# A change to a kernel

A Trainium2 kernel in raw Bass. Each change is traced through the code before it is run; then its result is given, and at the end why.

## The inputs

The reference program's inputs, by name, type and shape:

~~~text
x: float32 [4, 1024, 256]
ctx_1024: float32 [4, 77, 256]
g_xattn: float32 [1]
g_ffn: float32 [1]
L0_xattn_Wq: float32 [256, 256]
L0_xattn_Wk: float32 [256, 256]
L0_xattn_Wv: float32 [256, 256]
L0_xattn_Wo: float32 [256, 256]
L0_xattn_bq: float32 [256]
L0_xattn_bk: float32 [256]
L0_xattn_bv: float32 [256]
L0_xattn_bo: float32 [256]
L0_ffn_Wg: float32 [256, 8]
L0_ffn_W1: float32 [8, 256, 512]
L0_ffn_W2: float32 [8, 512, 256]
~~~

## The kernel

This version passes the check below. Parts that the changes do not touch are left out, as marked.

~~~python
from contextlib import ExitStack
import numpy as np
import concourse.bass as bass
from concourse import mybir
F32 = mybir.dt.float32
F32R = mybir.dt.float32r
BF16 = mybir.dt.bfloat16
I32 = mybir.dt.int32
ALU = mybir.AluOpType
ACT = mybir.ActivationFunctionType
AX = mybir.AxisListType
P = 128
B, S, D = 4, 1024, 256
KEYS = 77
HEADS, DH = 16, 16
E, H = 8, 512
EPS = 1e-5
LOW = -3e38
N = B * S
NT = N // P
DC = D // P
HC = H // P
UNITS = 2 * NT
UH = HEADS // 2
UC = UH * KEYS
QH = UH // 2
QC = QH * KEYS
KC = -(-UC // P)
UPAD = KC * P
WIN = 3
VW = DH + 1
HEAD0 = [min(P * i // KEYS, UH - WIN) for i in range(KC)]
GT = 2
NG = NT // GT
GPB = NG // B
CHOICES = 2
NJ = (CHOICES * N + E * (P - 1)) // P
NJE = NJ + NJ % 2
NC = NT * CHOICES
XBUF = 5
XG = 9
TP = 8
RL = 4
HW = 512
# ... lines 45 to 65 left out
def build(nc, x, ctx_in, g_xattn, g_ffn, wq, wk, wv, wo, bq, bk, bv, bo, wg, w1, w2, consts, out):
    _, at = constants()
    x1_dram = nc.dram_tensor("x1_scratch", (N, D), F32).ap()
    xn2_dram = nc.dram_tensor("xn2_scratch", (N, D), F32).ap()
    y_dram = nc.dram_tensor("y_scratch", (CHOICES * N + NJ * P, D), F32).ap()
# ... lines 71 to 76 left out
    with ctx:
        def sem(name):
            return ctx.enter_context(nc.semaphore(name))
        def place(stack, name, shape, dt=F32):
            return stack.enter_context(nc.sbuf_tensor(name, shape, dt))
        cst = place(ctx, "cst", [P, at["iota"][0]])
        C = lambda name: cst[:, at[name][0]:at[name][1]]
# ... lines 84 to 86 left out
        gates = place(ctx, "gates", [P, 2])
        tg = place(ctx, "tg", [P, 2])
# ... lines 89 to 100 left out
        EW = DC * H
# ... lines 102 to 161 left out
        with ExitStack() as r:
            PART = NT // 2
# ... lines 164 to 186 left out
        with ExitStack() as m:
# ... lines 188 to 199 left out
            CT = 4
        YW = CT * CHOICES * D
        y_in = [w[:, i * YW:(i + 1) * YW].bitcast(F32).rearrange("p (t k d) -> p t k d", k=CHOICES, d=D)
                for w in (w1hi, w1lo) for i in range(E * EW // YW)]
        pair = [ctx.enter_context(nc.psum_tensor(f"pair{i}", [P, 2, HW], F32)) for i in range(4)]
        bank = [pair[i // 2][:, i % 2, :] for i in range(8)]
# ... lines 206 to 208 left out
        d_const, d_ctx, d_wk, d_wv, d_wq, d_wo, d_bk, d_bq, d_bv, d_bo, d_gate = (
            sem("d_" + n) for n in ("const", "ctx", "wk", "wv", "wq", "wo", "bk", "bq", "bv", "bo", "gate"))
# ... lines 211 to 216 left out
        p_init, p_xb, p_wlo = (sem("p_" + n) for n in ("init", "xb", "wlo"))
        p_kblock, p_klo, p_wqo, v_bo, v_bvw, v_ctxT, t_bo, a_wq, a_wo = (
            sem(n) for n in ("p_kblock", "p_klo", "p_wqo", "v_bo", "v_bvw", "v_ctxT", "t_bo", "a_wq", "a_wo"))
        p_own, p_nr1, p_nr2, p_xnT, p_q = (sem("p_" + n) for n in ("own", "nr1", "nr2", "xnT", "q"))
        a_xn, a_xn2, a_xnTf, a_qf = (sem("a_" + n) for n in ("xn", "xn2", "xnTf", "qf"))
        v_bn1, v_bn2, v_max, v_recip, v_ones = (sem("v_" + n) for n in ("bn1", "bn2", "max", "recip", "ones"))
        t_ctx, t_k, t_v = (sem("t_" + n) for n in ("ctx", "k", "v"))
        t_xnT, t_q, t_score, t_probT, t_pv, t_attnT, t_wo, t_xn2T, t_logit = (
            sem("t_" + n) for n in ("xnT", "q", "score", "probT", "pv", "attnT", "wo", "xn2T", "logit"))
        a_tanh, a_ctxT, a_kT, a_khi = (sem("a_" + n) for n in ("tanh", "ctxT", "kT", "khi"))
        a_xnT, a_q, a_exp, a_probT, a_attnT, a_xn2T, a_whi = (
            sem("a_" + n) for n in ("xnT", "q", "exp", "probT", "attnT", "xn2T", "whi"))
        v_init, v_kblock, v_klo, v_vals, v_var1, v_sub, v_attn, v_attnT = (
            sem("v_" + n) for n in ("init", "kblock", "klo", "vals", "var1", "sub", "attn", "attnT"))
# ... lines 231 to 234 left out
        d_cst2 = sem("d_cst2")
        t_rank, t_list = sem("t_rank"), sem("t_list")
        d_x1all = sem("d_x1all")
        d_xg = [sem(f"d_xg{i}") for i in range(XG)]
        d_ys = [sem(f"d_ys{i}") for i in range(2)]
        d_yin = [sem(f"d_yin{i}") for i in range(NT // CT)]
        d_out = sem("d_out")
        t_xgT, t_h, t_hT, t_y = (sem("t_" + n) for n in ("xgT", "h", "hT", "y"))
        a_xgT, a_relu, a_hT, a_y = (sem("a_" + n) for n in ("xgT", "relu", "hT", "y"))
        v_xgT, v_hsq, v_hT, v_out = (sem("v_" + n) for n in ("xgT", "hsq", "hT", "out"))
        SLOTS = range(-9, UNITS + 14)
        UB = UNITS // B
        def tile_at(s, lag):
            t, odd = divmod(s - lag, 2)
            return t if not odd and 0 <= t < NT else None
        def group_at(s, lead):
            g, off = divmod(s + lead, 2 * GT)
            return g if not off and 0 <= g < NG else None
        attnT_tile = lambda s: tile_at(s, 3)
        wo_tile = lambda s: tile_at(s, 4)
        norm2_stats = lambda s: tile_at(s, 5)
        norm2_apply = lambda s: tile_at(s, 6)
        xn2T_tile = lambda s: tile_at(s, 7)
        logit_tile = lambda s: tile_at(s, 8)
        norm1_stats = lambda s: group_at(s, 9)
        norm1_apply = lambda s: group_at(s, 8)
        xnT_group = lambda s: group_at(s, 7)
        q_group = lambda s: group_at(s, 5)
        count_group = lambda s: group_at(s, -14)
        def value_step(s):
            for b in range(B):
                at_slots = [-9, -6, -5, -2, -1] if b == 0 else [UB * b - k for k in (15, 11, 7, 4, 3)]
                if s in at_slots:
                    return b * KC + at_slots.index(s)
        def key_step(s):
            for b in range(B):
                for c in range(DC):
                    if s == (c - 5 if b == 0 else UB * b - 12 + 4 * c):
                        return b, c
        def key_split(s):
            step = key_step(s)
            if step and step[0] == 0:
                return step
            step = key_step(s - 1)
            return step if step and step[0] else None
        def weight_piece(s):
            return s // 8 if s % 8 == 2 and 0 <= s // 8 < E else None
        def unit(u):
            return u if 0 <= u < UNITS else None
        def shared_steps(s):
            steps = (("xn2T", xn2T_tile(s)), ("logit", logit_tile(s)), ("count", count_group(s)),
                     ("attnT", attnT_tile(s)), ("wo", wo_tile(s)), ("xnT", xnT_group(s)), ("q", q_group(s)), ("value", value_step(s)))
            return [step for step in steps if step[1] is not None]
# ... lines 288 to 294 left out
        def route_plan(s):
            plan = []
            for lag, names in ((11, first_steps), (12, second_steps[:4]), (13, second_steps[4:]),
                               (14, [None, None] + place_steps), (17, rank_steps)):
                g = group_at(s, -lag)
                if g is not None:
                    plan += [name and (name, g) for name in names]
            return plan
        route_order = [step for s in SLOTS for step in route_plan(s) if step]
        routed_at = {step: n + 2 for n, step in enumerate(route_order)}
        ROUTED = 1 + len(route_order)
        x1_stores = [GT * len(range(i, NG, XBUF)) for i in range(XBUF)]
        def part_of(w, e):
            return w[:, e * EW:(e + 1) * EW]
        def key_block(b, c):
            return (kT[:, c, b * KEYS:(b + 1) * KEYS].unsqueeze(1).broadcast_to([P, UH, KEYS]),
                    C("kmask").unsqueeze(2).broadcast_to([P, UH, KEYS]))
        def ctx_copies(c):
            return (ctxT[:, c, :, :].rearrange("p b (r k) -> p b r k", k=KEYS),
                    bank[c][:, 0:B * KEYS].rearrange("p (b k) -> p b k", k=KEYS).unsqueeze(2).broadcast_to([P, B, 3, KEYS]))
        block = ctx.enter_context(nc.Block())
        @block.sync
        def _(sp):
            sp.dma_start(cst[:, :], consts[:, 0:at["iota"][0]]).then_inc(d_const, 16)
            sp.dma_start(wk_sb[:, :, :], wk.rearrange("(c p) n -> p c n", p=P)).then_inc(d_wk, 16)
            def load_x(g):
                if g >= XBUF:
                    sp.wait_ge(d_x1[g % XBUF], 16 * GT * (g // XBUF))
                    sp.wait_ge(a_xn2, GT * (g - XBUF + 1))
                sp.dma_start(xs[g % XBUF][:, :, :], x_rows[:, GT * g:GT * g + GT, :]).then_inc(d_x[g % XBUF], 16)
            load_x(0)
            sp.dma_start(wq_sb[:, :, :], wq.rearrange("(c p) n -> p c n", p=P)).then_inc(d_wq, 16)
            load_x(1)
            sp.dma_start(wo_sb[:, :, :], wo.rearrange("(c p) n -> p c n", p=P)).then_inc(d_wo, 16)
            sp.dma_start(wg_sb[:, :, :], wg.rearrange("(c p) n -> p c n", p=P)).then_inc(d_wo, 16)
            for g in range(2, XBUF):
                load_x(g)
            def load_w1(k):
                if k >= 2:
                    sp.wait_ge(p_wlo, k - 1)
                sp.dma_start(raw[k % 2][:, :].rearrange("p (c n) -> p c n", c=DC),
                             w1[k].rearrange("(c p) n -> p c n", p=P)).then_inc(d_raw[k % 2], 16)
            load_w1(0)
            load_w1(1)
            for s in SLOTS:
# ... lines 340 to 343 left out
                if t is not None:
                    sp.wait_ge(v_x1, t + 1)
                    sp.dma_start(x1_rows[:, t, :], xs[t // GT % XBUF][:, t % GT, :]).then_inc(d_x1[t // GT % XBUF], 16)
                t = norm2_apply(s)
                if t is not None:
                    sp.wait_ge(a_xn2, t + 1)
                    sp.dma_start(xn2_dram[t * P:(t + 1) * P, :], xn2[:, :]).then_inc(d_xn2, 16)
                    if t % GT == GT - 1 and t // GT + XBUF < NG:
                        load_x(t // GT + XBUF)
            def load_w2(k):
                if k >= 4:
                    sp.wait_ge(p_w2lo, k - 3)
                sp.dma_start(raw2[k % 4][:, :].rearrange("p (c n) -> p c n", c=HC),
                             w2[k].rearrange("(c p) n -> p c n", p=P)).then_inc(d_raw2[k % 4], 16)
            sp.wait_ge(p_wlo, E)
            for k in range(2):
                load_w2(k)
            sp.wait_ge(v_logit, NT)
            sp.wait_ge(d_xn2, 16 * NT)
            for i in range(XBUF):
                sp.wait_ge(d_x1[i], 16 * x1_stores[i])
            sp.dma_start(cst2[:, :], consts[:, at["iota"][0]:]).then_inc(d_cst2, 16)
            for k in range(2, E):
                load_w2(k)
            sp.wait_ge(p_w2lo, E)
            sp.wait_ge(v_places, 1)
            sp.dma_start(x1_all[:, :, :], x1_rows).then_inc(d_x1all, 16)
            for i in range(2):
                sp.wait_ge(d_ys[i], 16 * len(range(i, NJ, 2)))
            for c in range(NT // CT):
                sp.dma_start(y_in[c], y_rows[:, c * CT:(c + 1) * CT, :, :]).then_inc(d_yin[c], 16)
            for c in range(NT // CT):
                sp.wait_ge(v_out, c + 1)
                sp.dma_start(out_rows[:, c * CT:(c + 1) * CT, :], x1_all[:, c * CT:(c + 1) * CT, :]).then_inc(d_out, 16)
            sp.wait_ge(d_out, 16 * (NT // CT))
        @block.gpsimd
        def _(pool):
            pool.memset(ones[:, :], 1.0).then_inc(p_init, 1)
            pool.memset(half[:, :], -0.5).then_inc(p_init, 1)
            pool.memset(vals[:, :, :, :, :], 0.0).then_inc(p_init, 1)
            for c in range(DC):
                pool.dma_start(bk_sb[:, c:c + 1], bk[c * P:(c + 1) * P].unsqueeze(1)).then_inc(d_bk, 16)
            for c in range(DC):
                pool.dma_start(bq_sb[:, c:c + 1], bq[c * P:(c + 1) * P].unsqueeze(1)).then_inc(d_bq, 16)
            for c in range(DC):
                pool.dma_start(bv_sb[:, c:c + 1], bv[c * P:(c + 1) * P].unsqueeze(1)).then_inc(d_bv, 16)
            pool.dma_start(bo_sb[:, :], bo.partition_broadcast(P)).then_inc(d_bo, 16)
            pool.wait_ge(a_wq, 1)
            pool.tensor_tensor(wqlo[:, :, :], wq_sb[:, :, :], wqhi[:, :, :].bitcast(F32), ALU.subtract).then_inc(p_wqo, 1)
            pool.wait_ge(a_wo, 1)
            pool.tensor_tensor(wolo[:, :, :], wo_sb[:, :, :], wohi[:, :, :].bitcast(F32), ALU.subtract).then_inc(p_wqo, 1)
            pool.wait_ge(p_init, 2)
            own = [0]
            def link(ins):
                own[0] += 1
                ins.then_inc(p_own, 1)
                pool.wait_ge(p_own, own[0])
            def scales(mv, ve, rs, nm, nr, done):
                pool.tensor_scalar(nm, mv[:, :, 0], -1.0, None, ALU.mult)
                link(pool.tensor_scalar(ve, mv[:, :, 1], EPS, None, ALU.add))
                link(pool.tensor_tensor(rs, ve, half[:, 0:ve.shape[1]], ALU.pow))
                pool.tensor_tensor(nr, nm, rs, ALU.mult).then_inc(done, 1)
            for s in SLOTS:
                t = norm2_stats(s)
# ... lines 408 to 417 left out
                if g is not None:
                    pool.wait_ge(a_xn, g + 1)
                    pool.wait_ge(v_bo, 1)
                    bo_b = bo_sb[:, :].unsqueeze(1).broadcast_to([P, GT, D])
                    pool.tensor_tensor(xs[g % XBUF][:, :, :], xs[g % XBUF][:, :, :], bo_b, ALU.add).then_inc(p_xb, 1)
                step = key_split(s)
                if step and step[0]:
                    b, c = step
                    n = DC * (b - 1) + c
                    pool.wait_ge(v_klo, DC)
                    pool.wait_ge(a_khi, DC + n + 1)
                    pool.tensor_tensor(klo[b % 2][:, c, :], kblock[:, :, :].rearrange("p h k -> p (h k)"),
                                       khi[b % 2][:, c, :].bitcast(F32), ALU.subtract).then_inc(p_klo, 1)
                step = key_step(s)
                if step and step[0]:
                    b, c = step
                    pool.wait_ge(p_klo, DC * (b - 1) + c)
                    pool.wait_ge(v_klo, DC)
                    pool.tensor_tensor(kblock[:, :, :], *key_block(b, c), ALU.mult).then_inc(p_kblock, 1)
                g = xnT_group(s - 1)
                if g is not None:
                    pool.wait_ge(a_xnT, g + 1)
                    pool.tensor_tensor(xnTlo[:, :, :], xnT[:, :, :], xnThi[:, :, :].bitcast(F32),
                                       ALU.subtract).then_inc(p_xnT, 1)
                g = q_group(s - 1)
                if g is not None:
                    pool.wait_ge(a_q, g + 1)
                    pool.tensor_tensor(qTlo[g % 2][:, :, :], qT[:, :, :], qThi[g % 2][:, :, :].bitcast(F32),
                                       ALU.subtract).then_inc(p_q, 1)
                k = weight_piece(s)
                if k is not None:
                    pool.wait_ge(a_whi, k + 1)
                    pool.tensor_tensor(part_of(w1lo, k), raw[k % 2][:, :], part_of(w1hi, k).bitcast(F32),
                                       ALU.subtract).then_inc(p_wlo, 1)
            pool.wait_ge(v_logit, NT)
            pool.wait_ge(d_xn2, 16 * NT)
            for i in range(XBUF):
                pool.wait_ge(d_x1[i], 16 * x1_stores[i])
            for k in range(E):
                pool.wait_ge(a_w2hi, k + 1)
                pool.tensor_tensor(part_of(w2lo, k), raw2[k % 4][:, :], part_of(w2hi, k).bitcast(F32),
                                   ALU.subtract).then_inc(p_w2lo, 1)
            pool.wait_ge(v_gather, 1)
            def gather(j):
                if j >= XG:
                    pool.wait_ge(t_xgT, j - XG + 1)
                pool.indirect_dma_start(xg[j % XG][:, :], None, xn2_dram[:, :],
                                        bass.IndirectOffsetOnAxis(ap=gather_at[:, j:j + 1], axis=0)).then_inc(d_xg[j % XG], 16)
# ... lines 466 to 472 left out
                pool.indirect_dma_start(y_dram[:, :], bass.IndirectOffsetOnAxis(ap=scatter_at[:, j:j + 1], axis=0),
                                        y_sb[j % 2][:, :], None).then_inc(d_ys[j % 2], 16)
        @block.scalar
        def _(act):
            act.dma_start(ctx_sb[:, :, :], ctx_in.rearrange("b k d -> k b d")).then_inc(d_ctx, 16)
            act.dma_start(wv_sb[:, :, :], wv.rearrange("(c p) n -> p c n", p=P)).then_inc(d_wv, 16)
            act.dma_start(gates[:, 0:1], g_xattn.partition_broadcast(P)).then_inc(d_gate, 16)
            act.dma_start(gates[:, 1:2], g_ffn.partition_broadcast(P)).then_inc(d_gate, 16)
            act.wait_ge(t_ctx, 1)
            act.activation(*ctx_copies(0), ACT.Copy).then_inc(a_ctxT, 1)
            act.wait_ge(d_wq, 16)
            act.activation(wqhi[:, :, :], wq_sb[:, :, :], ACT.Copy).then_inc(a_wq, 1)
            act.wait_ge(d_bk, 16 * DC)
            for c in range(DC):
                act.wait_ge(t_k, c + 1)
                act.activation(kT[:, c, :], bank[2 + c][:, 0:B * KEYS], ACT.Identity,
                               bias=bk_sb[:, c:c + 1]).then_inc(a_kT, 1)
            act.wait_ge(d_wo, 32)
            act.activation(wohi[:, :, :], wo_sb[:, :, :], ACT.Copy).then_inc(a_wo, 1)
            act.wait_ge(d_gate, 32)
            act.activation(tg[:, :], gates[:, :], ACT.Tanh).then_inc(a_tanh, 1)
            act.wait_ge(d_bq, 16 * DC)
            for s in SLOTS:
                u = unit(s - 1)
                if u is not None:
                    if u >= 2:
                        act.wait_ge(t_pv, u - 1)
                    act.wait_ge(t_probT, 2 * u + 1)
                    act.activation(probT[u % 2][:, 0:3, :].rearrange("p c n -> p (c n)"), t_bank[0][:, 0:3 * P],
                                   ACT.Copy).then_inc(a_probT, 1)
                    act.wait_ge(t_probT, 2 * u + 2)
                    act.activation(probT[u % 2][:, 3:KC, :].rearrange("p c n -> p (c n)"), t_bank[1][:, 0:(KC - 3) * P],
                                   ACT.Copy).then_inc(a_probT, 1)
                g = xnT_group(s - 1)
                if g is not None:
                    act.wait_ge(a_xnTf, g + 1)
                    act.wait_ge(t_q, g)
                    act.activation(xnThi[:, :, :], xnT[:, :, :], ACT.Copy).then_inc(a_xnT, 1)
                g = q_group(s - 1)
                if g is not None:
                    act.wait_ge(a_qf, g + 1)
                    if g >= 2:
                        act.wait_ge(t_score, 2 * GT * (g - 1))
                    act.activation(qThi[g % 2][:, :, :], qT[:, :, :], ACT.Copy).then_inc(a_q, 1)
                t = norm2_apply(s)
                if t is not None:
# ... lines 519 to 521 left out
                    act.activation(xn2[:, :], xs[t // GT % XBUF][:, t % GT, :], ACT.Identity,
                                   bias=nr2[:, 0:1], scale=rs2[:, 0:1]).then_inc(a_xn2, 1)
                t = xn2T_tile(s)
                if t is not None:
                    act.wait_ge(t_xn2T, t + 1)
                    act.wait_ge(t_logit, t)
                    act.activation(xn2T[:, :, :], shared_place["xn2T", t][:, 0:D].rearrange("p (c n) -> p c n", n=P),
                                   ACT.Copy).then_inc(a_xn2T, 1)
                u = unit(s + 1)
                if u is not None:
                    act.wait_ge(v_sub, u + 1)
                    act.activation(prob[u % 2][:, 0:UC], prob[u % 2][:, 0:UC], ACT.Exp,
                                   scale=DH ** -0.5).then_inc(a_exp, 1)
                t = attnT_tile(s)
                if t is not None:
                    act.wait_ge(t_attnT, t + 1)
                    act.wait_ge(t_wo, t)
                    act.activation(attnThi[:, :, :], shared_place["attnT", t][:, 0:D].rearrange("p (c n) -> p c n", n=P),
                                   ACT.Copy).then_inc(a_attnT, 1)
                g = xnT_group(s)
                if g is not None:
                    act.wait_ge(t_xnT, g + 1)
                    act.wait_ge(p_xnT, g)
                    act.activation(xnT[:, :, :].rearrange("p c n -> p (c n)"), shared_place["xnT", g],
                                   ACT.Copy).then_inc(a_xnTf, 1)
                g = q_group(s)
                if g is not None:
                    act.wait_ge(t_q, g + 1)
                    act.wait_ge(p_q, g)
                    for c in range(DC):
                        ins = act.activation(qT[:, c, :], shared_place["q", g][:, c * GT * P:(c + 1) * GT * P],
                                             ACT.Identity, bias=bq_sb[:, c:c + 1])
                    ins.then_inc(a_qf, 1)
                g = norm1_apply(s)
                if g is not None:
# ... lines 557 to 559 left out
                    for i in range(GT):
                        ins = act.activation(xn[:, i, :], xs[g % XBUF][:, i, :], ACT.Identity,
                                             bias=nr1[:, i:i + 1], scale=rs1[:, i:i + 1])
                    ins.then_inc(a_xn, 1)
                step = key_split(s)
                if step:
                    b, c = step
                    n = DC * b + c
                    if b:
                        act.wait_ge(p_kblock, n - DC + 1)
                    else:
                        act.wait_ge(v_kblock, n + 1)
                    act.activation(khi[b % 2][:, c, :], kblock[:, :, :].rearrange("p h k -> p (h k)"),
                                   ACT.Copy).then_inc(a_khi, 1)
                k = weight_piece(s)
                if k is not None:
                    act.wait_ge(d_raw[k % 2], 16 * (k // 2 + 1))
                    act.activation(part_of(w1hi, k), raw[k % 2][:, :], ACT.Copy).then_inc(a_whi, 1)
            for k in range(E):
                act.wait_ge(d_raw2[k % 4], 16 * (k // 4 + 1))
                act.activation(part_of(w2hi, k), raw2[k % 4][:, :], ACT.Copy).then_inc(a_w2hi, 1)
            def store_y(j):
                act.wait_ge(t_y, j + 1)
                if j >= 2:
                    act.wait_ge(d_ys[j % 2], 16 * (j // 2))
                act.activation(y_sb[j % 2][:, :], bank[6 + j % 2][:, 0:D], ACT.Copy).then_inc(a_y, 1)
            for j in range(-3, NJ + 1):
                if j == 3:
# ... lines 588 to 591 left out
                if 0 <= j < NJ:
# ... lines 593 to 595 left out
                    act.activation(hThi[j % 2][:, :, :].rearrange("p c n -> p (c n)"), bank[2 + j % 2][:, :],
                                   ACT.Copy).then_inc(a_hT, 1)
                if j + 3 < NJ:
                    i = j + 3
# ... lines 600 to 602 left out
                    act.activation(xgThi[i % 2][:, :, :].rearrange("p c n -> p (c n)"), bank[4 + i % 2][:, 0:D],
                                   ACT.Copy).then_inc(a_xgT, 1)
                if 0 <= j + 2 < NJ:
                    i = j + 2
                    act.wait_ge(t_h, i + 1)
                    act.wait_ge(v_hsq, i)
                    act.activation(hrelu[:, :], bank[i % 2][:, :], ACT.Relu).then_inc(a_relu, 1)
            store_y(NJ - 1)
        @block.tensor
        def _(pe):
            def three_pass(dst, hi_l, lo_l, hi_r, lo_r, n):
                passes = [(l, r) for l, r in ((hi_l, hi_r), (hi_l, lo_r), (lo_l, hi_r))]
                for k in range(n):
                    for i, (l, r) in enumerate(passes):
                        mm = pe.matmul(dst, l(k), r(k), start=(k == 0 and i == 0), stop=(k == n - 1 and i == 2))
                return mm
# ... lines 619 to 624 left out
                mm.then_inc(t_ctx, 1)
            pe.wait_ge(d_wk, 16)
            pe.wait_ge(a_ctxT, 1)
            pe.wait_ge(v_ctxT, 1)
            for c in range(DC):
                for d in range(DC):
                    mm = pe.matmul(bank[2 + c][:, 0:B * KEYS], wk_sb[:, d, c * P:(c + 1) * P],
                                   ctxT[:, d, :, 0:KEYS], start=(d == 0), stop=(d == DC - 1))
                mm.then_inc(t_k, 1)
            pe.wait_ge(v_bvw, 1)
            pe.wait_ge(d_wo, 32)
            for d in range(DC):
                mm = pe.matmul(bank[6][:, 0:D], bv_wide[:, d, :], wo_sb[:, d, :], start=(d == 0), stop=(d == DC - 1))
            mm.then_inc(t_bo, 1)
            pe.wait_ge(v_bo, 1)
            pe.wait_ge(d_wv, 16)
            shared_n = [0]
            def take_shared():
                if shared_n[0] >= 2:
                    what, n = shared_order[shared_n[0] - 2]
                    if what == "count":
                        pe.wait_ge(v_route, routed_at[f"count{GT - 1}", n])
                    else:
                        pe.wait_ge(drained_by[what], n + 1)
                shared_n[0] += 1
            for s in SLOTS:
                u = unit(s + 2)
# ... lines 652 to 697 left out
                if u is not None:
# ... lines 699 to 701 left out
                    if u % UB == 0:
                        pe.wait_ge(v_vals, (b + 1) * KC)
                        pe.wait_ge(v_ones, 1)
                    for i in range(KC):
                        mm = pe.matmul(v_bank[:, 0:UH * VW], probT[u % 2][:, i, :], vals[:, b, c, i, :],
# ... lines 707 to 716 left out
                if t is not None:
                    take_shared()
                    pe.wait_ge(v_attnT, t + 1)
                    pe.wait_ge(p_wqo, 2)
                    mm = three_pass(shared_place["wo", t][:, 0:D], lambda k: attnThi[:, k, :], lambda k: attnTlo[:, k, :],
                                    lambda k: wohi[:, k, :], lambda k: wolo[:, k, :], DC)
# ... lines 723 to 733 left out
                if g is not None:
                    take_shared()
                    pe.wait_ge(p_xnT, g + 1)
                    pe.wait_ge(p_wqo, 1)
                    for c in range(DC):
                        cs = slice(c * P, (c + 1) * P)
                        mm = three_pass(shared_place["q", g][:, c * GT * P:(c + 1) * GT * P],
                                        lambda k: wqhi[:, k, cs], lambda k: wqlo[:, k, cs],
                                        lambda k: xnThi[:, k, :], lambda k: xnTlo[:, k, :], DC)
                    mm.then_inc(t_q, 1)
                u = unit(s)
                if u is not None:
                    pe.wait_ge(a_exp, u + 1)
                    for i in range(KC):
                        tb = t_bank[i // 3]
                        if i == 3 and u:
                            pe.wait_ge(v_attn, u)
                        mm = pe.transpose(tb[:, (i % 3) * P:(i % 3 + 1) * P], prob[u % 2][:, i * P:(i + 1) * P], ident)
                        if i in (2, KC - 1):
                            mm.then_inc(t_probT, 1)
                n = value_step(s)
                if n is not None:
                    b, i = divmod(n, KC)
                    take_shared()
                    dst = shared_place["value", n][:, 0:2 * WIN * DH].rearrange("p (c n) -> p c n", c=2)
                    at0 = P * i % KEYS
# ... lines 760 to 813 left out
                                    lambda k: w(w2hi, k), lambda k: w(w2lo, k), HC)
                    mm.then_inc(t_y, 1)
        @block.vector
        def _(dve):
            own = [0]
            def link(ins):
                own[0] += 1
                ins.then_inc(v_own, 1)
                dve.wait_ge(v_own, own[0])
            for i in range(2):
                dve.memset(prob[i][:, UC:UPAD], 0.0).then_inc(v_init, 1)
            dve.wait_ge(d_const, 16)
            dve.wait_ge(p_init, 3)
            for i in range(KC):
                heads = vals[:, :, :, i, :].rearrange("p b c (h e) -> p (b c) h e", e=VW)
                ins = dve.tensor_copy(heads[:, :, HEAD0[i]:HEAD0[i] + WIN, DH],
                                      C("vmask")[:, i * WIN:(i + 1) * WIN].unsqueeze(1).broadcast_to([P, 2 * B, WIN]))
            ins.then_inc(v_ones, 1)
            dve.wait_ge(t_ctx, 2)
            dve.tensor_copy(*ctx_copies(1)).then_inc(v_ctxT, 1)
            dve.wait_ge(d_bv, 16 * DC)
            dve.tensor_copy(bv_wide[:, :, :], bv_sb[:, :].unsqueeze(2).broadcast_to([P, DC, P])).then_inc(v_bvw, 1)
            dve.wait_ge(d_bo, 16)
            dve.wait_ge(t_bo, 1)
            dve.wait_ge(a_tanh, 1)
            link(dve.tensor_tensor(bo_sb[:, :], bank[6][:, 0:D], bo_sb[:, :], ALU.add))
            dve.tensor_scalar(bo_sb[:, :], bo_sb[:, :], tg[:, 0:1], None, ALU.mult).then_inc(v_bo, 1)
            def route_step(name, g):
                ts = slice(g * GT, (g + 1) * GT)
                kind, i = (name[:-1], int(name[-1])) if name[-1].isdigit() else (name, 0)
                over_e = lambda a: a.unsqueeze(2).broadcast_to([P, GT, E])
                values = masked[:, :, :] if i else logits[:, ts, :]
                if kind == "best":
                    return dve.tensor_reduce(best[:, i, ts], values, AX.X, ALU.max)
                if kind == "equal":
                    return dve.tensor_tensor(chosen[:, :, :], values, over_e(best[:, i, ts]), ALU.is_equal)
                if kind == "lowest":
                    return dve.tensor_tensor(chosen[:, :, :], chosen[:, :, :],
                                             C("lowest").unsqueeze(1).broadcast_to([P, GT, E]), ALU.mult)
                if kind == "key":
                    return dve.tensor_reduce(key[:, :], chosen[:, :, :], AX.X, ALU.max)
                if kind == "pick":
                    return dve.tensor_tensor(pick[:, i, ts, :], chosen[:, :, :], over_e(key[:, :]), ALU.is_equal)
                if kind == "masked":
                    return dve.scalar_tensor_tensor(out=masked[:, :, :], in0=pick[:, 0, ts, :], scalar=LOW,
                                                    in1=logits[:, ts, :], op0=ALU.mult, op1=ALU.add)
                if kind == "both":
                    dve.wait_ge(t_rank, g)
                    return dve.tensor_tensor(both[:, :, :], pick[:, 0, ts, :], pick[:, 1, ts, :], ALU.add)
                counts = shared_place["count", g][:, 0:2 * GT * E].rearrange("p (i t e) -> p i t e", i=2, e=E)
                if kind == "place":
                    dve.wait_ge(t_rank, g + 1)
                    return dve.tensor_tensor(place_te[:, i, :], counts[:, 0, i, :], count[:, :], ALU.add)
                if kind == "count":
                    return dve.tensor_tensor(count[:, :], counts[:, 1, i, :], count[:, :], ALU.add)
                if kind == "placed":
                    return dve.tensor_tensor(placed[:, :, :, :], pick[:, :, ts, :], place_te[:, :, :].unsqueeze(1)
                                             .broadcast_to([P, CHOICES, GT, E]), ALU.mult)
                if kind == "rank":
                    return dve.tensor_reduce(rank[:, :, ts], placed[:, :, :, :], AX.X, ALU.add)
            dve.memset(count[:, :], 0.0).then_inc(v_route, 1)
            for s in SLOTS:
                plan = route_plan(s)
                def route_one():
                    if plan and plan[0]:
                        dve.wait_ge(v_route, routed_at[plan[0]] - 1)
                        route_step(*plan[0]).then_inc(v_route, 1)
                    if plan:
                        plan.pop(0)
                u1 = unit(s + 1)
                if u1 is not None:
                    dve.wait_ge(t_score, u1 + 1)
                    dve.wait_ge(v_sub, u1)
                    scores = pair[u1 % 2][:, :, 0:QC].rearrange("p j (h k) -> p j h k", k=KEYS)
                    dve.tensor_reduce(rowmax[:, :].rearrange("p (j h) -> p j h", j=2), scores, AX.X,
# ... lines 889 to 894 left out
                if u1 is not None:
# ... lines 896 to 898 left out
                    dve.tensor_tensor(prob[u1 % 2][:, 0:UC].rearrange("p (j h k) -> p j h k", j=2, k=KEYS), scores,
                                      rowmax[:, :].rearrange("p (j h) -> p j h", j=2).unsqueeze(3)
                                      .broadcast_to([P, 2, QH, KEYS]), ALU.subtract).then_inc(v_sub, 1)
                if t2 is not None:
                    dve.wait_ge(v_bn2, t2 + 1)
# ... lines 904 to 911 left out
                if u is not None:
# ... lines 913 to 915 left out
                    pv = v_bank[:, 0:UH * VW].rearrange("p (h e) -> p h e", e=VW)
                    dve.reciprocal(recip[:, :], pv[:, :, DH]).then_inc(v_recip, 1)
                route_one()
                g = norm1_stats(s)
                if g is not None:
# ... lines 921 to 923 left out
                    for i in range(GT):
                        ins = dve.bn_stats(st1[:, i, :], xs[g % XBUF][:, i, :])
                    ins.then_inc(v_bn1, 1)
                if u is not None:
                    dve.wait_ge(v_recip, u + 1)
                    if c == 0 and t:
                        dve.wait_ge(t_attnT, t)
                    dve.tensor_tensor(attn[:, c * P:(c + 1) * P].rearrange("p (h e) -> p h e", e=DH),
                                      pv[:, :, 0:DH], recip[:, :].unsqueeze(2).broadcast_to([P, UH, DH]),
                                      ALU.mult).then_inc(v_attn, 1)
                route_one()
                t = attnT_tile(s)
                if t is not None:
                    dve.wait_ge(a_attnT, t + 1)
                    dve.tensor_tensor(attnTlo[:, :, :], shared_place["attnT", t][:, 0:D].rearrange("p (c n) -> p c n", n=P),
                                      attnThi[:, :, :].bitcast(F32), ALU.subtract).then_inc(v_attnT, 1)
                if g is not None:
                    dve.wait_ge(v_bn1, g + 1)
                    for i in range(GT):
                        ins = dve.bn_aggr(mv1[:, i, :], st1[:, i, :])
                    ins.then_inc(v_var1, 1)
                t = wo_tile(s)
                if t is not None:
# ... lines 947 to 949 left out
                    dve.scalar_tensor_tensor(out=x1, in0=shared_place["wo", t][:, 0:D], scalar=tg[:, 0:1], in1=x1,
                                             op0=ALU.mult, op1=ALU.add).then_inc(v_x1, 1)
                n = value_step(s)
                if n is not None:
# ... lines 954 to 957 left out
                    dve.tensor_tensor(heads[:, :, HEAD0[i]:HEAD0[i] + WIN, 0:DH],
                                      shared_place["value", n][:, 0:2 * WIN * DH].rearrange("p (c w e) -> p c w e", c=2, e=DH),
                                      mask.unsqueeze(1).unsqueeze(3).broadcast_to([P, 2, WIN, DH]), ALU.mult).then_inc(v_vals, 1)
                route_one()
                step = key_step(s)
                if step and step[0] == 0:
                    c = step[1]
                    dve.wait_ge(a_kT, c + 1)
                    dve.wait_ge(v_klo, c)
                    dve.tensor_tensor(kblock[:, :, :], *key_block(0, c), ALU.mult).then_inc(v_kblock, 1)
                    dve.wait_ge(a_khi, c + 1)
                    dve.tensor_tensor(klo[0][:, c, :], kblock[:, :, :].rearrange("p h k -> p (h k)"),
                                      khi[0][:, c, :].bitcast(F32), ALU.subtract).then_inc(v_klo, 1)
                while plan:
                    route_one()
# ... lines 973 to 980 left out
            dve.wait_ge(d_cst2, 16)
            def step(ins):
                own[0] += 1
                ins.then_inc(v_own, 1)
                return own[0]
            def rows_of_part(q):
                if q >= 2:
                    dve.wait_ge(t_list, q - 1)
                dve.tensor_tensor(onehot_row[q % 2][:, :, :],
                                  row_i[:, q * PART:(q + 1) * PART].unsqueeze(2).broadcast_to([P, PART, P]),
                                  C2("iota").unsqueeze(1).broadcast_to([P, PART, P]), ALU.is_equal)
# ... lines 992 to 1014 left out
            def hits_of_part(q):
                if q >= 2:
                    dve.wait_ge(v_tile, (q - 1) * PART // TP)
                return step(dve.tensor_tensor(
                    hit[q % 2][:, :, :], tile_of[:, q * PART:(q + 1) * PART].unsqueeze(2).broadcast_to([P, PART, NJE]),
                    C2("iota")[:, 0:NJE].unsqueeze(1).broadcast_to([P, PART, NJE]), ALU.is_equal))
            made = [hits_of_part(0), hits_of_part(1)]
            for q in range(NC // PART):
# ... lines 1023 to 1026 left out
                for i in range(0, PART, TP):
                    t = (q * PART + i) % NT
                    dve.tensor_tensor(onehot_tile[q % 2][:, i:i + TP, :], hit[q % 2][:, i:i + TP, :],
                                      C2("token")[:, t:t + TP].unsqueeze(2).broadcast_to([P, TP, NJE]),
                                      ALU.mult).then_inc(v_tile, 1)
            dve.wait_ge(t_list, NC // PART)
            dve.tensor_scalar(second[:, :], bank[3][:, 0:NJ], 0.0, None, ALU.is_gt)
            link(dve.tensor_copy(code0[:, :], bank[2][:, 0:NJ]))
            tt(code[:, :], code0[:, :], bank[3][:, 0:NJ], ALU.add)
            dve.tensor_scalar(gather_at[:, :], code[:, :], -1.0, 0.0, ALU.add, ALU.max).then_inc(v_gather, 1)
            dve.tensor_scalar(empty[:, :], code[:, :], 0.0, None, ALU.is_equal)
            link(dve.scalar_tensor_tensor(out=yrow[:, :], in0=code[:, :], scalar=float(CHOICES), in1=second[:, :],
                                          op0=ALU.mult, op1=ALU.add))
            tt(empty[:, :], empty[:, :], C2("spare"), ALU.mult)
            dve.scalar_tensor_tensor(out=scatter_at[:, :], in0=yrow[:, :], scalar=-float(CHOICES), in1=empty[:, :],
                                     op0=ALU.add, op1=ALU.add).then_inc(v_lists, 1)
            tt(ended[:, :, :], bounds[0:1, 0:E - 1].unsqueeze(1).broadcast_to([1, NJ, E - 1]),
               C2("iota")[0:1, 0:NJ].unsqueeze(2).broadcast_to([1, NJ, E - 1]), ALU.is_le)
            link(dve.tensor_reduce(ended_n[:, :], ended[:, :, :], AX.X, ALU.add))
            dve.tensor_scalar(expert_at[:, :], ended_n[:, :], float(EW), None, ALU.mult).then_inc(v_places, 1)
            over_e = lambda a: a.unsqueeze(2).broadcast_to([P, NT, E])
            def exp_sum():
                dve.wait_ge(a_prob8, 1)
                return dve.tensor_reduce(total[:, :], weight8[:, :, :], AX.X, ALU.add)
# ... lines 1051 to 1063 left out
            for j in range(-3, NJ):
                if 0 <= j:
                    dve.wait_ge(a_hT, j + 1)
                    dve.tensor_tensor(hTlo[j % 2][:, :, :].rearrange("p c n -> p (c n)"), bank[2 + j % 2][:, :],
                                      hThi[j % 2][:, :, :].rearrange("p c n -> p (c n)").bitcast(F32),
                                      ALU.subtract).then_inc(v_hT, 1)
                if j + 3 < NJ:
                    i = j + 3
                    dve.wait_ge(a_xgT, i + 1)
                    dve.tensor_tensor(xgTlo[i % 2][:, :, :].rearrange("p c n -> p (c n)"), bank[4 + i % 2][:, 0:D],
                                      xgThi[i % 2][:, :, :].rearrange("p c n -> p (c n)").bitcast(F32),
                                      ALU.subtract).then_inc(v_xgT, 1)
                if 0 <= j + 2 < NJ:
                    i = j + 2
                    dve.wait_ge(a_relu, i + 1)
                    if i >= 2:
                        dve.wait_ge(t_hT, i - 1)
                    dve.tensor_tensor(hsq[i % 2][:, :], bank[i % 2][:, :], hrelu[:, :], ALU.mult).then_inc(v_hsq, 1)
                if j in weigh:
                    dve.wait_ge(v_route, ROUTED + sorted(weigh).index(j))
# ... lines 1084 to 1097 left out
_INS = ["x", "ctx_1024", "g_xattn", "g_ffn", "L0_xattn_Wq", "L0_xattn_Wk", "L0_xattn_Wv", "L0_xattn_Wo",
        "L0_xattn_bq", "L0_xattn_bk", "L0_xattn_bv", "L0_xattn_bo", "L0_ffn_Wg", "L0_ffn_W1", "L0_ffn_W2"]
def kernel(**inputs):
# ... lines 1101 to 1106 left out
    for name in _INS:
        a = _np.ascontiguousarray(inputs[name])
        arrays[f"in_{name}"] = a
        args.append(nc.dram_tensor(f"in_{name}", a.shape, _mybir.dt.from_np(a.dtype), kind="ExternalInput").ap())
    table = constants()[0]
    arrays["in_constants"] = table
    args.append(nc.dram_tensor("in_constants", table.shape, _mybir.dt.float32, kind="ExternalInput").ap())
    args.append(nc.dram_tensor("out", (B, S, D), _mybir.dt.float32, kind="ExternalOutput").ap())
# ... lines 1115 to 1118 left out
~~~

## The check

Each version is built for the chip and then run in the instruction-level simulator with its race detector on. The run must end, and the outputs must be finite and agree with the reference within bounds. A version can fail by a data race, a semaphore race, a deadlock, NaN or inf, wrong values, a read of memory that it has not written, or a refusal by the build. The simulator fills memory that was never written with NaN and refuses most reads of bytes that still belong to an earlier tile.

## Change 1, to the kernel above

~~~diff
--- before.py
+++ after.py
@@ -244,6 +244,7 @@
         v_xgT, v_hsq, v_hT, v_out = (sem("v_" + n) for n in ("xgT", "hsq", "hT", "out"))
         SLOTS = range(-9, UNITS + 14)
         UB = UNITS // B
+        EARLY = SLOTS[0] + 1
         def tile_at(s, lag):
             t, odd = divmod(s - lag, 2)
             return t if not odd and 0 <= t < NT else None
@@ -323,7 +324,10 @@
                     sp.wait_ge(a_xn2, GT * (g - XBUF + 1))
                 sp.dma_start(xs[g % XBUF][:, :, :], x_rows[:, GT * g:GT * g + GT, :]).then_inc(d_x[g % XBUF], 16)
             load_x(0)
+            sp.dma_start(bo_sb[:, :], bo.partition_broadcast(P)).then_inc(d_bo, 16)
             sp.dma_start(wq_sb[:, :, :], wq.rearrange("(c p) n -> p c n", p=P)).then_inc(d_wq, 16)
+            for c in range(DC):
+                sp.dma_start(bq_sb[:, c:c + 1], bq[c * P:(c + 1) * P].unsqueeze(1)).then_inc(d_bq, 16)
             load_x(1)
             sp.dma_start(wo_sb[:, :, :], wo.rearrange("(c p) n -> p c n", p=P)).then_inc(d_wo, 16)
             sp.dma_start(wg_sb[:, :, :], wg.rearrange("(c p) n -> p c n", p=P)).then_inc(d_wo, 16)
@@ -380,18 +384,13 @@
         def _(pool):
             pool.memset(ones[:, :], 1.0).then_inc(p_init, 1)
             pool.memset(half[:, :], -0.5).then_inc(p_init, 1)
-            pool.memset(vals[:, :, :, :, :], 0.0).then_inc(p_init, 1)
             for c in range(DC):
                 pool.dma_start(bk_sb[:, c:c + 1], bk[c * P:(c + 1) * P].unsqueeze(1)).then_inc(d_bk, 16)
             for c in range(DC):
-                pool.dma_start(bq_sb[:, c:c + 1], bq[c * P:(c + 1) * P].unsqueeze(1)).then_inc(d_bq, 16)
-            for c in range(DC):
                 pool.dma_start(bv_sb[:, c:c + 1], bv[c * P:(c + 1) * P].unsqueeze(1)).then_inc(d_bv, 16)
-            pool.dma_start(bo_sb[:, :], bo.partition_broadcast(P)).then_inc(d_bo, 16)
+            pool.memset(vals[:, :, :, :, :], 0.0).then_inc(p_init, 1)
             pool.wait_ge(a_wq, 1)
             pool.tensor_tensor(wqlo[:, :, :], wq_sb[:, :, :], wqhi[:, :, :].bitcast(F32), ALU.subtract).then_inc(p_wqo, 1)
-            pool.wait_ge(a_wo, 1)
-            pool.tensor_tensor(wolo[:, :, :], wo_sb[:, :, :], wohi[:, :, :].bitcast(F32), ALU.subtract).then_inc(p_wqo, 1)
             pool.wait_ge(p_init, 2)
             own = [0]
             def link(ins):
@@ -434,6 +433,9 @@
                     pool.wait_ge(p_klo, DC * (b - 1) + c)
                     pool.wait_ge(v_klo, DC)
                     pool.tensor_tensor(kblock[:, :, :], *key_block(b, c), ALU.mult).then_inc(p_kblock, 1)
+                if s == EARLY:
+                    pool.wait_ge(a_wo, 1)
+                    pool.tensor_tensor(wolo[:, :, :], wo_sb[:, :, :], wohi[:, :, :].bitcast(F32), ALU.subtract).then_inc(p_wqo, 1)
                 g = xnT_group(s - 1)
                 if g is not None:
                     pool.wait_ge(a_xnT, g + 1)
@@ -482,15 +484,6 @@
             act.activation(*ctx_copies(0), ACT.Copy).then_inc(a_ctxT, 1)
             act.wait_ge(d_wq, 16)
             act.activation(wqhi[:, :, :], wq_sb[:, :, :], ACT.Copy).then_inc(a_wq, 1)
-            act.wait_ge(d_bk, 16 * DC)
-            for c in range(DC):
-                act.wait_ge(t_k, c + 1)
-                act.activation(kT[:, c, :], bank[2 + c][:, 0:B * KEYS], ACT.Identity,
-                               bias=bk_sb[:, c:c + 1]).then_inc(a_kT, 1)
-            act.wait_ge(d_wo, 32)
-            act.activation(wohi[:, :, :], wo_sb[:, :, :], ACT.Copy).then_inc(a_wo, 1)
-            act.wait_ge(d_gate, 32)
-            act.activation(tg[:, :], gates[:, :], ACT.Tanh).then_inc(a_tanh, 1)
             act.wait_ge(d_bq, 16 * DC)
             for s in SLOTS:
                 u = unit(s - 1)
@@ -571,6 +564,16 @@
                         act.wait_ge(v_kblock, n + 1)
                     act.activation(khi[b % 2][:, c, :], kblock[:, :, :].rearrange("p h k -> p (h k)"),
                                    ACT.Copy).then_inc(a_khi, 1)
+                if s == EARLY:
+                    act.wait_ge(d_bk, 16 * DC)
+                    for c in range(DC):
+                        act.wait_ge(t_k, c + 1)
+                        act.activation(kT[:, c, :], bank[2 + c][:, 0:B * KEYS], ACT.Identity,
+                                       bias=bk_sb[:, c:c + 1]).then_inc(a_kT, 1)
+                    act.wait_ge(d_wo, 32)
+                    act.activation(wohi[:, :, :], wo_sb[:, :, :], ACT.Copy).then_inc(a_wo, 1)
+                    act.wait_ge(d_gate, 32)
+                    act.activation(tg[:, :], gates[:, :], ACT.Tanh).then_inc(a_tanh, 1)
                 k = weight_piece(s)
                 if k is not None:
                     act.wait_ge(d_raw[k % 2], 16 * (k // 2 + 1))
@@ -634,9 +637,8 @@
             pe.wait_ge(v_bvw, 1)
             pe.wait_ge(d_wo, 32)
             for d in range(DC):
-                mm = pe.matmul(bank[6][:, 0:D], bv_wide[:, d, :], wo_sb[:, d, :], start=(d == 0), stop=(d == DC - 1))
+                mm = pe.matmul(bank[4][:, 0:D], bv_wide[:, d, :], wo_sb[:, d, :], start=(d == 0), stop=(d == DC - 1))
             mm.then_inc(t_bo, 1)
-            pe.wait_ge(v_bo, 1)
             pe.wait_ge(d_wv, 16)
             shared_n = [0]
             def take_shared():
@@ -744,6 +746,8 @@
                 u = unit(s)
                 if u is not None:
                     pe.wait_ge(a_exp, u + 1)
+                    if u == 0:
+                        pe.wait_ge(v_bo, 1)
                     for i in range(KC):
                         tb = t_bank[i // 3]
                         if i == 3 and u:
@@ -823,21 +827,10 @@
             for i in range(2):
                 dve.memset(prob[i][:, UC:UPAD], 0.0).then_inc(v_init, 1)
             dve.wait_ge(d_const, 16)
-            dve.wait_ge(p_init, 3)
-            for i in range(KC):
-                heads = vals[:, :, :, i, :].rearrange("p b c (h e) -> p (b c) h e", e=VW)
-                ins = dve.tensor_copy(heads[:, :, HEAD0[i]:HEAD0[i] + WIN, DH],
-                                      C("vmask")[:, i * WIN:(i + 1) * WIN].unsqueeze(1).broadcast_to([P, 2 * B, WIN]))
-            ins.then_inc(v_ones, 1)
             dve.wait_ge(t_ctx, 2)
             dve.tensor_copy(*ctx_copies(1)).then_inc(v_ctxT, 1)
             dve.wait_ge(d_bv, 16 * DC)
             dve.tensor_copy(bv_wide[:, :, :], bv_sb[:, :].unsqueeze(2).broadcast_to([P, DC, P])).then_inc(v_bvw, 1)
-            dve.wait_ge(d_bo, 16)
-            dve.wait_ge(t_bo, 1)
-            dve.wait_ge(a_tanh, 1)
-            link(dve.tensor_tensor(bo_sb[:, :], bank[6][:, 0:D], bo_sb[:, :], ALU.add))
-            dve.tensor_scalar(bo_sb[:, :], bo_sb[:, :], tg[:, 0:1], None, ALU.mult).then_inc(v_bo, 1)
             def route_step(name, g):
                 ts = slice(g * GT, (g + 1) * GT)
                 kind, i = (name[:-1], int(name[-1])) if name[-1].isdigit() else (name, 0)
@@ -873,6 +866,19 @@
                     return dve.tensor_reduce(rank[:, :, ts], placed[:, :, :, :], AX.X, ALU.add)
             dve.memset(count[:, :], 0.0).then_inc(v_route, 1)
             for s in SLOTS:
+                if s == EARLY:
+                    dve.wait_ge(d_bo, 16)
+                    dve.wait_ge(t_bo, 1)
+                    dve.wait_ge(a_tanh, 1)
+                    link(dve.tensor_tensor(bo_sb[:, :], bank[4][:, 0:D], bo_sb[:, :], ALU.add))
+                    dve.tensor_scalar(bo_sb[:, :], bo_sb[:, :], tg[:, 0:1], None, ALU.mult).then_inc(v_bo, 1)
+                if s == EARLY:
+                    dve.wait_ge(p_init, 3)
+                    for i in range(KC):
+                        heads = vals[:, :, :, i, :].rearrange("p b c (h e) -> p (b c) h e", e=VW)
+                        ins = dve.tensor_copy(heads[:, :, HEAD0[i]:HEAD0[i] + WIN, DH],
+                                              C("vmask")[:, i * WIN:(i + 1) * WIN].unsqueeze(1).broadcast_to([P, 2 * B, WIN]))
+                    ins.then_inc(v_ones, 1)
                 plan = route_plan(s)
                 def route_one():
                     if plan and plan[0]:
~~~

### Trace

1. Hunks in order.
 - `EARLY = SLOTS[0] + 1` is -8.
 - sync takes over the `bo_sb` and `bq_sb` loads (`d_bo`, `d_bq`).
 - gpsimd: the `vals` memset (`p_init`) moves after the `bk` and `bv` DMAs; `bo` and `bq` loads leave; `wolo` (`p_wqo`) moves to s = -8.
 - scalar: the `kT`, `wohi` and `tg` work (`a_kT`, `a_wo`, `a_tanh`, banks 2 and 3) moves to s = -8.
 - tensor: the `bo` product goes from bank 6 to bank 4; the `v_bo` wait moves to `u == 0`, before the transposes.
 - vector: the `p_init` 3 wait with the `vals` ones column (`v_ones`), and the `bo_sb` update (`v_bo`), move to the start of s = -8.

2. Moved loads. `d_bo` receives one 16 and is awaited at 16. `d_bq` receives DC = 2 times 16 and is awaited at `16 * DC` = 32. All bytes go to the same columns as before. The DVE still waits `d_bo` before it rewrites `bo_sb`. sync issues plain fp32 copies, which its queue supports. These counts agree.

3. Does `p_wqo` keep its meaning? `wqlo` is still issued before the loop and `wolo` at s = -8, both on gpsimd. The q product waits 1 and the wo product waits 2. Which increment comes first? The value 1 should mean `wqlo`. The GPSIMD page says Pool instructions are no barrier between cores, yet an increment fires when all eight cores are done, and each core works through its own share in order, so `wolo` cannot be done everywhere before `wqlo`. In addition `wolo` waits `a_wo`, and the q product is first at s = -5. That holds.

4. Do the waits at s = -8 form a cycle?
 - DVE at s = -8 waits `t_bo`, `a_tanh` and `p_init` 3.
 - scalar at s = -8 reaches the new block after `norm1_apply(-8)`, group 0, whose `act.activation(xn...)` uses `rs1` and `nr1`. Its wait lines are left out; the scales come from gpsimd, fed by `v_var1`, which the DVE raises at s = -9 (`group_at(-9, 9)` = 0).
 - scalar then waits `t_k` 1 and 2, and `d_wo`, `d_gate`. PE raised `t_k` before its loop, and `t_bo` follows from `v_bvw`.
 - `a_tanh` therefore arrives without the DVE passing s = -8.
 - gpsimd at s = -8 waits `a_xn` 1, `v_bo` 1, then `a_wo` 1. scalar does not wait for `p_xb` on any printed line before these.
 Nothing printed closes a cycle.

5. PSUM. `bank[4][:, 0:D]` is written by PE and read by the DVE at s = -8. The next user of bank 4 could be `t_bank` or `v_bank`, whose definitions are partly left out (lines 206 to 208). PE waits `v_bo` before transpose 0 at s = 0, so a transpose bank is covered, and a v bank is written only later, from `probT`. Bank 6 is now free for shared steps from s = -9. `kT` reads banks 2 and 3 at s = -8. The scores that reuse them begin at `unit(s + 2)`, s = -2, and need `khi`, made from `kblock` after `a_kT`. The key split is at s = -5 and -4. So both reads precede.

6. `vals` is the remaining moved piece. Its writers are:
 - gpsimd: `pool.memset(vals[:, :, :, :, :], 0.0).then_inc(p_init, 1)`, the whole tensor.
 - DVE: the ones column `DH`, at the start of s = -8, after `dve.wait_ge(p_init, 3)`.
 - DVE: the value columns, `dve.tensor_tensor(heads[:, :, HEAD0[i]:HEAD0[i] + WIN, 0:DH], ... ).then_inc(v_vals, 1)` under `value_step(s)`.
 At which slots does the third run? For b = 0, `at_slots = [-9, -6, -5, -2, -1]`. So `value_step(-9)` = 0 * KC + 0 = 0, which is not None. The first value write is thus at s = -9, one slot before EARLY.

7. The DVE order is now as follows: memset of `prob`, `d_const`, `t_ctx` 2, `ctxT`, `d_bv` 32, `bv_wide`, memset of `count`, then slot -9: `bn_stats`, `bn_aggr`, the value write for n = 0, and only then slot -8 with `wait_ge(p_init, 3)`. Before the change `p_init` 3 came ahead of the whole loop. Does another chain order the memset before that write?
 - `d_bv`: its DMAs are issued by gpsimd before the memset, since the diff moved the memset below them. This wait says nothing about the memset.
 - The matmul for value 0: PE waits `t_ctx`'s inputs, `d_wk`, `a_ctxT`, `v_ctxT`, `v_bvw`, `d_wo`, `d_wv`. `take_shared` has no wait for the first two steps. The old `pe.wait_ge(v_bo, 1)`, which carried `p_init` 3 through the DVE, has gone to u = 0.
 - `v_var1` and `bn_stats` rest on the x load from sync, not on gpsimd.
 - scalar's `a_ctxT` and `a_wq` do not wait for gpsimd either.
 Lines 954 to 957 are left out. They must define `heads` and `mask`, and anything else in them is unseen; the printed lines contain no wait for `p_init` 3 ahead of this write, and the change adds none there.

8. What follows? gpsimd's memset of all of `vals` and the DVE's write of the head columns for b = 0, chunk 0 touch the same bytes on two engines with no printed semaphore between them. The Trainium skill's architecture page says engines run in parallel and synchronize only through semaphores. If the memset lands later, those value columns become zero and the first batch's attention is wrong; if it lands earlier, the values survive. Either way the pair is unordered. The next value write, at s = -6, follows the s = -8 wait and is ordered.

9. The ones column itself is written after `p_init` 3, and `v_ones` is awaited by PE at `u % UB == 0`. Columns 0:DH and column DH are disjoint. `v_own` numbering in `link` is still consistent, since `own` counts on the DVE alone and the bo update is its first use. `half` is used on gpsimd after `p_init` 2; could the vals increment stand in for one of the two? The three memsets are in order on each core, so 2 means `ones` and `half` are complete.

10. Weighing. Deadlock, bank reuse and load counts close on printed lines. The value write at s = -9 against the `vals` memset does not: the only wait ordering them now sits at s = -8. The race detector would meet this pair on any schedule, before output values are compared. The forecast is a data race on `vals`; wrong values would be the consequence if the memset came late.

Verdict before the run: it fails with a data race (chance of passing: 6 in 100).

### Result

The version failed with a data race.

~~~text
RaceCondition: Single-core race (core 0)
WRITE(vals) without proper synchronization with prior op WRITE(vals) which is Pool instruction #11, but this WRITE is only synchronized with Pool instructions through #4.
Prior Instruction I-299 :  PL Memset out=[dt.float32@vals_set:[[5440, 128], [1, 5440]]] mode=Const constant=0  update:S[p_init]++1
Current Instruction I-11155 : DVE TensorTensor wait:S[t_v]>=1 out=[dt.float32@vals_set:[[5440, 128], [680, 2], [17, 3], [1, 16]]] in=[dt.float32@pair3_set:[[1024, 128], [1, 96]], dt.float32@cst_set+264:[[287, 128], [0, 2], [1, 3], [0, 16]]] op=AluOpType.mult  update:S[v_vals]++1
~~~

## Trying a fix

Steps 6 to 8 found it: the `DVE TensorTensor` I-11155 is the value write at slot -9, and I-299, Pool #11, the `vals` memset; the DVE knows Pool only through #4. A `p_init` 3 wait on the value branch supplies the order and leaves the moved work at `EARLY`.

~~~diff
--- before.py
+++ after.py
@@ -958,4 +958,6 @@
                 n = value_step(s)
                 if n is not None:
+                    if n == 0:
+                        dve.wait_ge(p_init, 3)
                     b, i = divmod(n, KC)
                     dve.wait_ge(t_v, n + 1)
~~~

The memset's `p_init` increment now precedes value write 0, and later value writes follow on the DVE. gpsimd waits for no engine before that memset, so no cycle arises, and `p_init` still ends at 3. The remaining risk is a second fault that the race hid, most likely at bank 4 or where the early `v_bo` wait on tensor used to order something in the left-out lines. The printed waits cover the cases traced, so passing is likely. Chance of passing: 88 in 100.

The patched version passed the check.

The run confirms that a `p_init` 3 wait ahead of value write 0 removes the race, and that no second fault stops the check; the patched version was not run on a chip. The patch cures the fault. It gives up only the freedom of the DVE's slot -9 write to run ahead of the memset, and makes the wait at `EARLY` redundant. A wait before the slot loop would also order the pair, but would hold back the slot -9 statistics too.

## Why change 1 failed

The deciding rule is on the Trainium skill's architecture page: engines run in parallel and synchronize only through semaphores. Before the change, the `p_init` 3 wait ahead of the DVE's slot loop protected the first value write, and the PE's `pe.wait_ge(v_bo, 1)` before its own loop carried the same order a second way. On a chip, a memset landing last would zero chunk 0's value columns for batch 0.

The trace in hindsight. The forecast was right. Steps 6 and 7 decided it: they placed the first value write one slot before the moved wait and tested the other chains. The message closes step 7's doubt about the left-out lines ahead of the write.

One side claim is false. Step 5 says of banks 2 and 3 that "The scores that reuse them begin at `unit(s + 2)`, s = -2". Scores use `pair[u1 % 2]`, so unit 0 at s = -2 takes banks 0 and 1; banks 2 and 3 are reused by unit 1, at s = -1. The conclusion stands.

Step 4's gpsimd waits on `a_xn` and `v_bo` are printed, but the slot of that block rests on left-out lines, as do the transpose and v banks of step 5. The patched version's pass shows no deadlock and no race there.

To carry over. When a wait moves from before a slot loop into one of its slots, list the slot numbers of every access it guarded. An access that now comes earlier needs another chain of waits that still orders it; check that the same change has not moved the wait on another engine that carried that chain.
